# A change to a kernel

A Trainium2 kernel in raw Bass. Each change is traced through the code before it is run; then its result is given, and at the end why.

## The inputs

From the reference program:

~~~python
kernel_name = 'mk_flamingo_gated_d1_seqx_r4_4b00b1'
~~~

The reference program's inputs, by name, type and shape:

~~~text
x: float32 [8, 256, 512]
fside_S2_0: float32 [256]
ctx_2048: float32 [8, 256, 512]
g_xattn: float32 [1]
g_ffn: float32 [1]
L0_xattn_k: float32 [32, 512]
L0_ffn_router_w: float32 [512, 8]
L0_ffn_gate_w: float32 [8, 512, 1024]
L0_ffn_up_w: float32 [8, 512, 1024]
L0_ffn_down_w: float32 [8, 1024, 512]
~~~

## The kernel

This version passes the check below. Parts that the changes do not touch are left out, as marked.

~~~python
import concourse.bass as bass
from concourse import mybir
from contextlib import ExitStack
def flamingo_layer_kernel(
    nc: bass.Bass,
    x_rows: bass.AP,
    ctx_cols: bass.AP,
    skip: bass.AP,
    g_xattn: bass.AP,
    g_ffn: bass.AP,
    k: bass.AP,
    router_w: bass.AP,
    gate_w: bass.AP,
    up_w: bass.AP,
    down_w: bass.AP,
    out: bass.AP,
):
    f32 = mybir.dt.float32
    f32r = mybir.dt.float32r
    i32 = mybir.dt.int32
    ALU = mybir.AluOpType
    ACT = mybir.ActivationFunctionType
    AX = mybir.AxisListType.X
    P = 128
    G, _, L = x_rows.shape
    H = k.shape[0]
    J = 8
    NB = P // (2 * J)
    LB = L // P
    COL = NB * J * J
    E, _, I = gate_w.shape
    IB = I // P
    TILES = G + E - 1
    EPS = 1e-5
    NOBODY = 2 * G * P
    KPAD = P + L
    CH = 4
    CW = LB * I // CH
    MW = CH * CW
    kpad = nc.dram_tensor("kpad", [H, KPAD], f32)
    strips = nc.dram_tensor("strips", [H, P, L], f32)
    x2_dram = nc.dram_tensor("x2_dram", [G, P, L], f32)
    xn2_dram = nc.dram_tensor("xn2_dram", [G, P, L], f32)
    sorted_x = nc.dram_tensor("sorted_x", [TILES * P, L + 1], f32)
    base = (nc.sbuf_base + 31) // 32 * 32
    place = [base]
    def put(name, shape, dt=f32, at=None):
        size = 4
        for n in shape[1:]:
            size *= n
        size = (size + 31) // 32 * 32
        if at is None:
            at = place
        t = nc.alloc_sbuf_tensor_at(name, shape, dt, offset=at[0])
        at[0] += size
        return t
    ident = put("ident", [P, P])
    ones = put("ones", [P, P])
# ... lines 59 to 61 left out
    bounds = put("bounds", [P, G])
    iota_t = put("iota_t", [P, TILES])
    tanh_x = put("tanh_x", [P, 1])
    tanh_f = put("tanh_f", [P, 1])
    logits = put("logits", [P, G, E])
    pos = put("pos", [P, G], i32)
    tile_q = put("tile_q", [1, TILES], i32)
    load_e = put("load_e", [1, E], i32)
    end_q = put("end_q", [1, E], i32)
    mark_pool = put("mark_pool", [P, 3])
    mark_dve = put("mark_dve", [P, 1])
    stats = put("stats", [P, 6])
    mv1 = put("mv1", [P, 2])
    ve1 = put("ve1", [P, 1])
    sd1 = put("sd1", [P, 1])
    rs1 = put("rs1", [P, 1])
    mv2 = put("mv2", [P, 2])
    ve2 = put("ve2", [P, 1])
    sd2 = put("sd2", [P, 1])
    rs2 = put("rs2", [P, 1])
    raw = put("raw", [P, CH, CW])
# ... lines 83 to 136 left out
    ends = [put(f"ends{n}", [P, E], f32, rt) for n in range(4)]
# ... lines 138 to 144 left out
    sel_end = put("sel_end", [P, E], f32, rt)
    last_q = put("last_q", [P, E], f32, rt)
    past = put("past", [P, TILES, E], f32, rt)
    tq_f = put("tq_f", [P, TILES], f32, rt)
    ctx = ExitStack()
    with ctx:
        def sem(name):
            return ctx.enter_context(nc.semaphore(name))
        psum = [ctx.enter_context(nc.psum_tensor(f"bank{n}", [P, 512], f32)) for n in range(4)]
        pairs = [ctx.enter_context(nc.psum_tensor(f"pair{n}", [P, 1024], f32)) for n in range(2)]
        y_bank = psum
        v_bank = pairs[0][:, 0:512]
        att_bank = pairs[0][:, 512:1024]
        x2T_bank = pairs[1][:, 0:512]
        log_bank = pairs[1][:, 512:512 + E]
        s_const = sem("s_const")
        s_kzero = sem("s_kzero")
        s_kcopy = sem("s_kcopy")
        s_strip = [sem(f"s_strip{n}") for n in range(3)]
        s_zfill = sem("s_zfill")
        s_small = sem("s_small")
        s_tanh = sem("s_tanh")
        s_x = [sem(f"s_x{n}") for n in range(2)]
        s_c = [sem(f"s_c{n}") for n in range(2)]
        s_cK = [sem(f"s_cK{n}") for n in range(2)]
        s_r = [sem(f"s_r{n}") for n in range(2)]
        s_t = sem("s_t")
        s_x2st = [sem(f"s_x2st{n}") for n in range(2)]
# ... lines 173 to 203 left out
        def wait(eng, s, value):
            if isinstance(value, int) and value <= 0:
                return
            eng.wait_ge(s, value)
        def stages(eng, body):
            body(0, 0, 0)
            body(1, 1, 0)
            with eng.Fori(1, G // 2 - 1) as pair:
                body(2 * pair, 0, pair)
                body(2 * pair + 1, 1, pair)
            body(G - 2, 0, G // 2 - 1)
            body(G - 1, 1, G // 2 - 1)
        def blk(g, size=1):
            if isinstance(g, int):
                return slice(g * size, (g + 1) * size)
            return bass.ds(g * size, size)
        def known(g, test):
            return test(g) if isinstance(g, int) else True
        s_ready = [sem(f"s_ready_{n}") for n in ("gate", "up", "down")]
# ... lines 223 to 228 left out
        def raw_chunk(kind, c):
            return raw[:, c, :] if kind < 2 else raw[:, c, :].rearrange("p (k n) -> p k n", k=2)
        GATE, UP, DOWN = range(3)
        def load_matrix(eng, kind, e, before=None, q_before=0):
            for c in range(CH):
                if before is not None:
                    eng.wait_ge(s_ready[before], q_before * CH + (c + 1))
                eng.dma_start(raw_chunk(kind, c), weight_chunk(kind, e, c)).then_inc(s_wraw[c], 16)
        def slot_parts(kind, slot, c):
            if kind == 2:
                return down_hi[:, c * CW:(c + 1) * CW], down_lo[:, c * CW:(c + 1) * CW]
            w = gate if kind == 0 else up
            o = slot * 2 * MW + c * CW
            return w[:, o:o + CW], w[:, o + MW:o + MW + CW]
        with nc.Block() as block:
            @block.sync
            def _(eng):
                def rows(dram, g):
                    return dram[blk(g), :, :].rearrange("o p n -> (o p) n")
                def load_x(g, u, n):
                    wait(eng, s_xn, g - 1)
                    eng.dma_start(x_in[:, u, :], rows(x_rows, g)).then_inc(s_x[u], 16)
                def load_cK(g, u):
                    wait(eng, s_kv, 2 * (g - 1))
                    wait(eng, s_skip, g - 1)
                    eng.dma_start(cK[:, u, :], rows(ctx_cols, g)).then_inc(s_cK[u], 16)
                def load_cT(g, u):
                    wait(eng, s_p, (g - 1) * 2 * LB)
                    wait(eng, s_skp, g - 1)
                    eng.dma_start(cT[:, u, :], rows(ctx_cols, g)).then_inc(s_c[u], 16)
                def strip_of(g):
                    return bass.AP(kpad, 2 * g * KPAD + P, [[KPAD, 2], [-1, P], [1, L]])
                STRIP_PARTS = [range(1), range(1, G // 2), range(G // 2, G)]
                def make_strips(part):
                    for a in STRIP_PARTS[part]:
                        eng.dma_start(strips[2 * a:2 * a + 2, :, :], strip_of(a)).then_inc(s_strip[part], 16)
                def load_t(g):
                    wait(eng, s_thi, g)
                    wait(eng, s_tlo, g)
                    part = 2 if not isinstance(g, int) or g >= G // 2 else min(g, 1)
                    eng.wait_ge(s_strip[part], 16 * len(STRIP_PARTS[part]))
                    eng.dma_start(t_raw[:, :, :], strips[blk(g, 2), :, :].rearrange("h p n -> p h n"))\
                       .then_inc(s_t, 16)
                def store_x2(g, u):
                    eng.wait_ge(s_x2, g + 1)
                    eng.dma_start(rows(x2_dram, g), x_res[:, u, :]).then_inc(s_x2st[u], 16)
                def store_xn2(g):
                    eng.wait_ge(s_xn2, g + 1)
                    eng.dma_start(rows(xn2_dram, g), xn2[:, :]).then_inc(s_xnst, 16)
                def stage(g, u, n):
                    if known(g, lambda g: g < G - 2):
                        load_x(g + 2, u, n)
                    if known(g, lambda g: g < G - 1):
                        load_cK(g + 1, 1 - u)
                    load_cT(g, u)
                    if known(g, lambda g: g < G - 1):
                        load_t(g + 1)
                    if known(g, lambda g: g >= 2):
                        store_x2(g - 2, u)
                        store_xn2(g - 2)
                        eng.wait_ge(s_x2st[u], 16 * n)
                    eng.dma_start(x_res[:, u, :], rows(x_rows, g)).then_inc(s_r[u], 16)
                    if isinstance(g, int) and g == 0:
                        make_strips(2)
                    if isinstance(g, int) and g == G - 2:
                        eng.wait_ge(s_const, 2)
                        load_matrix(eng, GATE, 0)
                        for t in range(TILES):
                            eng.dma_start(sorted_x[t * P:(t + 1) * P, :], fill[:, :]).then_inc(s_zfill, 16)
                eng.dma_start(kpad[:, P:KPAD], k).then_inc(s_kcopy, 16)
                load_x(0, 0, 0)
                eng.wait_ge(s_const, 1)
                eng.dma_start(kpad[:, 0:P], fill[0:H, 0:P]).then_inc(s_kzero, 16)
                load_x(1, 1, 0)
                load_cK(0, 0)
                eng.wait_ge(s_kcopy, 16)
                eng.wait_ge(s_kzero, 16)
                make_strips(0)
                load_t(0)
                make_strips(1)
                eng.dma_start(tanh_x[:, :], bass.AP(g_xattn.tensor, 0, [[0, P], [1, 1]])).then_inc(s_small, 16)
                eng.dma_start(tanh_f[:, :], bass.AP(g_ffn.tensor, 0, [[0, P], [1, 1]])).then_inc(s_small, 16)
                eng.dma_start(skip_b[:, :], bass.AP(skip.tensor, 0, [[0, P], [1, G * 2 * J]])).then_inc(s_small, 16)
                eng.dma_start(router[:, :, :], router_w.rearrange("(b p) e -> p b e", p=P)).then_inc(s_small, 16)
                stages(eng, stage)
                for g in (G - 2, G - 1):
                    store_x2(g, g % 2)
                    store_xn2(g)
                for u in range(2):
                    eng.wait_ge(s_x2st[u], 16 * (G // 2))
                eng.wait_ge(s_xnst, 16 * G)
                eng.wait_ge(s_zfill, 16 * TILES)
            @block.gpsimd
            def _(eng):
                nc.gpsimd.memset(fill[:, 0:L], 0.0).then_inc(s_const, 1)
                nc.gpsimd.memset(fill[:, L:L + 1], float(NOBODY)).then_inc(s_const, 1)
                nc.gpsimd.memset(ident[:, :], 0.0).then_inc(s_const, 1)
                nc.gpsimd.memset(ones[:, :], 1.0).then_inc(s_const, 1)
                eng.wait_ge(s_const, 4)
                nc.gpsimd.affine_select(out=ident[:, :], in_=ident[:, :], compare_op=ALU.not_equal, fill=1.0,
                                        base=0, pattern=[[-1, P]], channel_multiplier=1).then_inc(s_const, 1)
# ... lines 330 to 334 left out
                def outer(g, u, n, hh):
                    h = 2 * g + hh
                    if hh == 0:
                        eng.wait_ge(s_vT, g + 1)
                        eng.wait_ge(s_cK[u], 16 * (n + 1))
                    wait(eng, s_khi, h - 1)
                    wait(eng, s_klo, h - 1)
                    v = vT[:, u, :].rearrange("p (a r) -> p a r", r=2 * J)[:, :, hh * J:(hh + 1) * J]
                    c = cK[:, u, :].rearrange("p (a r) -> p a r", r=2 * J)[:, :, hh * J:(hh + 1) * J]
                    nc.gpsimd.tensor_tensor(
                        kv[:, hh, :].rearrange("p (a i j) -> p a i j", i=J, j=J),
                        v.unsqueeze(3).broadcast_to([P, LB * NB, J, J]),
                        c.unsqueeze(2).broadcast_to([P, LB * NB, J, J]), ALU.mult).then_inc(s_kv, 1)
                def skip_first(g, u):
                    a = LB * NB
                    wait(eng, s_skw, g)
                    wait(eng, s_skip, g)
                    s_g = skip_b[:, blk(g, 2 * J)]
                    nc.gpsimd.tensor_tensor(
                        vc[:, :].rearrange("p (a r) -> p a r", r=2 * J),
                        vT[:, u, :].rearrange("p (a r) -> p a r", r=2 * J),
                        s_g.unsqueeze(1).broadcast_to([P, a, 2 * J]), ALU.mult).then_inc(s_skv, 1)
                    eng.wait_ge(s_skv, g + 1)
                    nc.gpsimd.tensor_tensor(vc[:, :], vc[:, :], cK[:, u, :], ALU.mult).then_inc(s_skip, 1)
                def skip_last(g, u, n):
                    eng.wait_ge(s_skw, g + 1)
                    eng.wait_ge(s_c[u], 16 * (n + 1))
                    wait(eng, s_att, g - 1)
                    nc.gpsimd.tensor_tensor(
                        prod[:, u, J, :].rearrange("p (a h j) -> p a h j", h=2, j=J),
                        cT[:, u, :].rearrange("p (a h j) -> p a h j", h=2, j=J),
                        skip_w[:, :, :].unsqueeze(3).broadcast_to([P, LB * NB, 2, J]), ALU.mult)\
                        .then_inc(s_skp, 1)
                def add_pairs(g, u, hh):
                    eng.wait_ge(s_p, (2 * g + hh + 1) * LB)
                    terms = prod[:, u, 0:J, :].rearrange("p i (a r) -> p i a r", r=2 * J)[:, :, :, hh * J:(hh + 1) * J]
                    nc.gpsimd.tensor_tensor(terms[:, 0:J // 2], terms[:, 0:J // 2], terms[:, J // 2:J], ALU.add)\
                        .then_inc(s_add, 1)
                def before_conv(g, u, n):
                    outer(g, u, n, 0)
                    skip_first(g, u)
                    outer(g, u, n, 1)
                def stage(g, u, n):
                    if known(g, lambda g: g >= 1):
                        add_pairs(g - 1, 1 - u, 1)
                    skip_last(g, u, n)
                    if known(g, lambda g: g < G - 1):
                        before_conv(g + 1, 1 - u, n + u)
                    add_pairs(g, u, 0)
                eng.wait_ge(s_small, 64)
                before_conv(0, 0, 0)
                stages(eng, stage)
                add_pairs(G - 1, 1, 1)
            @block.scalar
            def _(act):
                def root1(g):
                    act.wait_ge(s_var1, g + 1)
                    nc.scalar.activation(sd1[:, :], ve1[:, :], ACT.Sqrt).then_inc(s_sd1, 1)
                def strip_hi(g, u):
                    act.wait_ge(s_t, 16 * (g + 1))
                    wait(act, s_y, (g - 1) * 2 * LB)
                    nc.scalar.activation(t_hi[:, u, :, :], t_raw[:, :, :], ACT.Copy).then_inc(s_thi, 1)
                def v_out(g, u):
                    act.wait_ge(s_vtr, g + 1)
                    wait(act, s_kv, 2 * (g - 1))
                    wait(act, s_skip, g - 1)
                    nc.scalar.activation(vT[:, u, :], v_bank, ACT.Copy).then_inc(s_vT, 1)
                def kv_high(g, u, hh):
                    h = 2 * g + hh
                    act.wait_ge(s_kv, h + 1)
                    wait(act, s_y, (h - 3) * LB)
                    nc.scalar.activation(kv_hi[:, u, hh, :], kv[:, hh, :], ACT.Copy).then_inc(s_khi, 1)
                def logits_out(g):
                    act.wait_ge(s_log, g + 1)
                    nc.scalar.activation(logits[:, blk(g), :].rearrange("p o e -> p (o e)"), log_bank, ACT.Copy)\
                        .then_inc(s_logc, 1)
                def root2(g):
                    act.wait_ge(s_var2, g + 1)
                    nc.scalar.activation(sd2[:, :], ve2[:, :], ACT.Sqrt).then_inc(s_sd2, 1)
# ... lines 414 to 418 left out
                def stage(g, u, n):
                    more = known(g, lambda g: g < G - 1)
                    before = known(g, lambda g: g >= 1)
                    if known(g, lambda g: g < G - 2):
                        root1(g + 2)
                    if more:
                        kv_high(g + 1, 1 - u, 0)
                    if known(g, lambda g: g >= 2):
                        logits_out(g - 2)
                    if before:
                        root2(g - 1)
                    if more:
                        strip_hi(g + 1, 1 - u)
                        kv_high(g + 1, 1 - u, 1)
                    if known(g, lambda g: g < G - 2):
                        v_out(g + 2, u)
                    if before:
                        xn2T_out(g - 1)
# ... lines 437 to 441 left out
                kv_high(0, 0, 0)
                act.wait_ge(s_small, 64)
                nc.scalar.activation(tanh_x[:, :], tanh_x[:, :], ACT.Tanh).then_inc(s_tanh, 1)
                nc.scalar.activation(tanh_f[:, :], tanh_f[:, :], ACT.Tanh).then_inc(s_tanh, 1)
# ... lines 446 to 452 left out
            def _(dve):
                def norm_first(src, mv, ve, done, steps, g):
# ... lines 455 to 458 left out
                    dve.wait_ge(steps, 3 * g + 2)
                    nc.vector.tensor_scalar(ve[:, :], mv[:, 1:2], EPS, None, ALU.add).then_inc(done, 1)
                def norm_last(dst, src, mv, sd, rs, s_sd, done, steps, g):
                    dve.wait_ge(s_sd, g + 1)
# ... lines 463 to 466 left out
                def ln1(g, u, n):
                    dve.wait_ge(s_x[u], 16 * (n + 1))
                    norm_first(x_in[:, u, :], mv1, ve1, s_var1, s_ln1, g)
                    wait(dve, s_vtr, g)
                    norm_last(xn[:, :], x_in[:, u, :], mv1, sd1, rs1, s_sd1, s_xn, s_ln1, g)
                def strip_lo(g, u):
                    dve.wait_ge(s_thi, g + 1)
                    wait(dve, s_y, (g - 1) * 2 * LB)
                    nc.vector.tensor_tensor(t_lo[:, u, :, :], t_raw[:, :, :], t_hi[:, u, :, :].bitcast(f32),
                                            ALU.subtract).then_inc(s_tlo, 1)
                def kv_low(g, u, hh):
                    h = 2 * g + hh
                    dve.wait_ge(s_khi, h + 1)
                    wait(dve, s_y, (h - 3) * LB)
                    nc.vector.tensor_tensor(kv_lo[:, u, hh, :], kv[:, hh, :], kv_hi[:, u, hh, :].bitcast(f32),
                                            ALU.subtract).then_inc(s_klo, 1)
                def product(g, u, n, hh, lb):
                    h = 2 * g + hh
                    if hh == 0 and lb == 0:
                        dve.wait_ge(s_c[u], 16 * (n + 1))
                        wait(dve, s_att, g - 1)
                    dve.wait_ge(s_y, h * LB + lb + 1)
                    c = cT[:, u, lb * P:(lb + 1) * P].rearrange("p (b r) -> p b r", r=2 * J)
                    c = c[:, :, hh * J:(hh + 1) * J].unsqueeze(3).broadcast_to([P, NB, J, J])
                    dst = prod[:, u, 0:J, lb * P:(lb + 1) * P].rearrange("p i (b r) -> p b i r", r=2 * J)
                    nc.vector.tensor_tensor(dst[:, :, :, hh * J:(hh + 1) * J],
                                            y_bank[lb][:, :].rearrange("p (b i j) -> p b i j", i=J, j=J),
                                            c, ALU.mult).then_inc(s_p, 1)
                def residual(g, u, n):
                    dve.wait_ge(s_att, g + 1)
# ... lines 497 to 500 left out
                def ln2_first(g, u):
                    dve.wait_ge(s_x2, g + 1)
                    norm_first(x_res[:, u, :], mv2, ve2, s_var2, s_ln2, g)
                def ln2_last(g, u):
                    wait(dve, s_x2tr, g)
                    wait(dve, s_xnst, 16 * g)
                    norm_last(xn2[:, :], x_res[:, u, :], mv2, sd2, rs2, s_sd2, s_xn2, s_ln2, g)
                def skip_sum(g):
                    dve.wait_ge(s_skip, g + 1)
                    wait(dve, s_skp, g)
                    nc.vector.tensor_reduce(skip_w[:, :, :],
                                            vc[:, :].rearrange("p (a h i) -> p a h i", h=2, i=J), AX, ALU.add)\
                        .then_inc(s_skw, 1)
                def stage(g, u, n):
                    more = known(g, lambda g: g < G - 1)
                    before = known(g, lambda g: g >= 1)
                    product(g, u, n, 0, 0)
                    product(g, u, n, 0, 1)
                    if known(g, lambda g: g < G - 2):
                        ln1(g + 2, u, n + 1)
                    product(g, u, n, 0, 2)
                    if before:
                        residual(g - 1, 1 - u, n - 1 + u)
                        ln2_first(g - 1, 1 - u)
                    product(g, u, n, 0, 3)
                    if before:
                        ln2_last(g - 1, 1 - u)
                    if more:
                        kv_low(g + 1, 1 - u, 0)
                        strip_lo(g + 1, 1 - u)
                    product(g, u, n, 1, 0)
                    product(g, u, n, 1, 1)
                    if more:
                        skip_sum(g + 1)
                    product(g, u, n, 1, 2)
                    if more:
                        kv_low(g + 1, 1 - u, 1)
                    product(g, u, n, 1, 3)
                ln1(0, 0, 0)
                ln1(1, 1, 0)
                strip_lo(0, 0)
                kv_low(0, 0, 0)
                skip_sum(0)
                kv_low(0, 0, 1)
                dve.wait_ge(s_tanh, 2)
                stages(dve, stage)
                residual(G - 1, 1, G // 2 - 1)
# ... lines 548 to 550 left out
            def _(pe):
                def transposes(bank, src, done):
                    for b in range(LB):
                        last = nc.tensor.transpose(bank[:, b * P:(b + 1) * P], src[:, b * P:(b + 1) * P],
                                                   ident[:, :])
                    last.then_inc(done, 1)
                def v_in(g):
                    pe.wait_ge(s_xn, g + 1)
                    wait(pe, s_vT, g)
                    transposes(v_bank, xn, s_vtr)
                def conv(g, u, hh, blocks):
                    h = 2 * g + hh
                    for lb in blocks:
# ... lines 564 to 568 left out
                        for mb in range(lb + 1):
                            d = lb - mb
                            for n, (t, v) in enumerate(((t_hi, kv_hi), (t_hi, kv_lo), (t_lo, kv_hi))):
                                last = nc.tensor.matmul(
                                    y_bank[lb][:, :], t[:, u, hh, d * P:(d + 1) * P],
                                    v[:, u, hh, mb * COL:(mb + 1) * COL],
                                    start=(mb == 0 and n == 0), stop=(mb == lb and n == 2))
                        last.then_inc(s_y, 1)
                def logits_of(g):
                    pe.wait_ge(s_xn2T, g + 1)
                    wait(pe, s_logc, g)
                    for b in range(LB):
                        last = nc.tensor.matmul(log_bank, xn2T[:, b, :], router[:, b, :],
                                                start=(b == 0), stop=(b == LB - 1))
                    last.then_inc(s_log, 1)
                def sum_heads(g, u):
                    pe.wait_ge(s_add, 2 * (g + 1))
# ... lines 586 to 588 left out
                    for lb in range(LB):
                        for i in terms:
                            last = nc.tensor.matmul(att_bank[:, lb * P:(lb + 1) * P],
                                                    prod[:, u, i, lb * P:(lb + 1) * P], ident[:, :],
                                                    start=(i == 0), stop=(i == J), is_transpose=True)
                    last.then_inc(s_att, 1)
                def x2_in(g):
                    pe.wait_ge(s_xn2, g + 1)
                    wait(pe, s_xn2T, g)
                    transposes(x2T_bank, xn2, s_x2tr)
                def stage(g, u, n):
                    before = known(g, lambda g: g >= 1)
                    conv(g, u, 0, (0, 1, 2))
                    if known(g, lambda g: g >= 2):
                        logits_of(g - 2)
                    if before:
                        sum_heads(g - 1, 1 - u)
                    conv(g, u, 0, (3,))
                    conv(g, u, 1, (0, 1, 2))
                    if known(g, lambda g: g < G - 2):
                        v_in(g + 2)
                    if before:
                        x2_in(g - 1)
                    conv(g, u, 1, (3,))
# ... lines 613 to 628 left out
        with nc.Block() as block:
            @block.sync
            def _(eng):
                for n in range(4):
                    q = G // 4
                    eng.dma_start(xn_all[:, n * q:(n + 1) * q, 0:L],
                                  xn2_dram[n * q:(n + 1) * q, :, :].rearrange("g p n -> p g n")).then_inc(s_xall[n], 16)
                load_matrix(eng, UP, 0, GATE, 0)
                load_matrix(eng, DOWN, 0, UP, 0)
            @block.scalar
            def _(act):
                for kind in (GATE, UP):
                    for c in range(CH):
                        act.wait_ge(s_wraw[c], 16 * (kind + 1))
                        nc.scalar.activation(slot_parts(kind, 0, c)[0], raw[:, c, :], ACT.Copy).then_inc(s_whi, 1)
            @block.tensor
            def _(pe):
                pe.wait_ge(s_hot, 1)
                flat = hot[:, :, :].rearrange("p g e -> p (g e)")
                nc.tensor.matmul(psum[0][:, 0:G * E], upper[:, :], flat, start=True, stop=True)
                nc.tensor.matmul(psum[1][:, 0:G * E], ones[:, :], flat, start=True, stop=True).then_inc(s_cnt, 1)
            @block.vector
            def _(dve):
                done = [0]
                def step(instruction):
                    done[0] += 1
                    instruction.then_inc(s_rt, 1)
                    dve.wait_ge(s_rt, done[0])
                V = nc.vector
# ... lines 658 to 678 left out
                step(V.tensor_reduce(n_tiles[:, :], over[:, :, :], AX, ALU.add))
                step(V.tensor_scalar(n_tiles[:, 0:1], n_tiles[:, 0:1], 1.0, None, ALU.max))
                step(V.tensor_scalar(used[:, :], n_tiles[:, :], 0.0, None, ALU.is_gt))
                step(V.tensor_copy(ends[0][:, :], n_tiles[:, :]))
                step(V.tensor_copy(ranks[0][:, :], used[:, :]))
                for n, shift in enumerate((1, 2, 4)):
                    for s in (ends, ranks):
                        V.tensor_copy(s[n + 1][:, 0:shift], s[n][:, 0:shift])
                        step(V.tensor_tensor(s[n + 1][:, shift:E], s[n][:, shift:E], s[n][:, 0:E - shift], ALU.add))
                end_e, rank_e = ends[3], ranks[3]
                step(V.tensor_tensor(base_e[:, :], end_e[:, :], n_tiles[:, :], ALU.subtract))
                step(V.tensor_scalar(base_e[:, :], base_e[:, :], float(P), None, ALU.mult))
                step(V.tensor_tensor(dst[:, :, :], src[:, :, :], total[:, :, :], ALU.subtract))
                step(V.tensor_tensor(dst[:, :, :], psum[0][:, 0:G * E].rearrange("p (g e) -> p g e", e=E),
                                     dst[:, :, :], ALU.add))
                step(V.tensor_tensor(dst[:, :, :], dst[:, :, :], base_e[:, :].unsqueeze(1).broadcast_to(ge), ALU.add))
                step(V.tensor_tensor(dst[:, :, :], dst[:, :, :], hot[:, :, :], ALU.mult))
                step(V.tensor_reduce(pos_f[:, :], dst[:, :, :], AX, ALU.add))
                V.tensor_copy(pos[:, :], pos_f[:, :]).then_inc(s_pos, 1)
                ee = [P, E, E]
                step(V.tensor_scalar(last_q[:, :], iota_e[:, :], rank_e[:, E - 1:E], -1.0, ALU.subtract, ALU.is_ge))
                step(V.tensor_scalar(last_q[:, :], last_q[:, :], float(TILES), None, ALU.mult))
                step(V.tensor_scalar(rank_e[:, :], rank_e[:, :], -1.0, None, ALU.add))
                step(V.tensor_tensor(match[:, :, :], rank_e[:, :].unsqueeze(1).broadcast_to(ee),
                                     iota_e[:, :].unsqueeze(2).broadcast_to(ee), ALU.is_equal))
                step(V.tensor_tensor(match[:, :, :], match[:, :, :], used[:, :].unsqueeze(1).broadcast_to(ee),
                                     ALU.mult))
                step(V.tensor_tensor(match2[:, :, :], match[:, :, :], iota_e[:, :].unsqueeze(1).broadcast_to(ee),
                                     ALU.mult))
                step(V.tensor_reduce(sel_e[:, :], match2[:, :, :], AX, ALU.add))
                step(V.tensor_tensor(match2[:, :, :], match[:, :, :], end_e[:, :].unsqueeze(1).broadcast_to(ee),
                                     ALU.mult))
                step(V.tensor_reduce(sel_end[:, :], match2[:, :, :], AX, ALU.add))
                step(V.tensor_tensor(sel_end[:, :], sel_end[:, :], last_q[:, :], ALU.max))
                te = [P, TILES, E]
                step(V.tensor_tensor(past[:, :, :], iota_t[:, :].unsqueeze(2).broadcast_to(te),
                                     sel_end[:, :].unsqueeze(1).broadcast_to(te), ALU.is_ge))
                step(V.tensor_reduce(tq_f[:, :], past[:, :, :], AX, ALU.add))
                V.tensor_copy(load_e[:, :], sel_e[0:1, :])
                V.tensor_copy(end_q[:, :], sel_end[0:1, :])
                V.tensor_copy(tile_q[:, :], tq_f[0:1, :]).then_inc(s_tab, 1)
                for kind in (GATE, UP):
                    for c in range(CH):
                        hi, lo = slot_parts(kind, 0, c)
                        dve.wait_ge(s_whi, kind * CH + c + 1)
                        V.tensor_tensor(lo, raw[:, c, :], hi.bitcast(f32), ALU.subtract).then_inc(s_ready[kind], 1)
            @block.gpsimd
            def _(eng):
                nc.gpsimd.iota(xn_all[:, :, L:L + 1], pattern=[[P, G]], base=0, channel_multiplier=1,
                               allow_small_or_imprecise_dtypes=True).then_inc(s_num, 1)
                eng.wait_ge(s_num, 1)
                eng.wait_ge(s_pos, 1)
                for g in range(G):
                    if g % (G // 4) == 0:
                        eng.wait_ge(s_xall[g // (G // 4)], 16)
                    nc.gpsimd.indirect_dma_start(
                        out=sorted_x[:, :], out_offset=bass.IndirectOffsetOnAxis(ap=pos[:, g:g + 1], axis=0),
                        in_=xn_all[:, g, :], in_offset=None).then_inc(s_scat[g], 16)
                for g in range(G):
                    eng.wait_ge(s_scat[g], 16)
# ... lines 739 to 742 left out
        s_xs = sem("s_xs")
# ... lines 744 to 755 left out
        s_ys = sem("s_ys")
        s_next = sem("s_next")
        s_held = sem("s_held")
        s_ids = sem("s_ids")
        s_clean = sem("s_clean")
        s_x2s = sem("s_x2s")
        s_add = sem("s_add_y")
        s_out = sem("s_out")
        FIRST = 5
        def tiles(eng, body):
            body(0)
            with eng.Fori(1, TILES - 2) as t:
                body(t)
            body(TILES - 2)
            body(TILES - 1)
        def flat(t):
            return t[:, :, :].rearrange("p b t -> p (b t)")
        with nc.Block() as block:
            @block.sync
            def _(eng):
                def expert(q):
                    return eng.value_load(load_e[0:1, blk(q)], min_val=0, max_val=E - 1)
                second_e = expert(1)
                load_matrix(eng, GATE, second_e, DOWN, 0)
                load_matrix(eng, UP, second_e, GATE, 1)
                def load_three(q, before, q_before):
                    ahead = expert(q + 2)
                    load_matrix(eng, GATE, ahead, before, q_before)
                    load_matrix(eng, UP, ahead, GATE, q + 2)
                    load_matrix(eng, DOWN, expert(q + 1), UP, q + 2)
                load_three(0, UP, 1)
                with eng.Fori(1, E - 2) as q:
                    load_three(q, DOWN, q)
                load_matrix(eng, DOWN, expert(E - 1), DOWN, E - 2)
            @block.vector
            def _(dve):
                def split_matrix(kind, slot, count):
                    for c in range(CH):
                        hi, lo = slot_parts(kind, slot, c)
                        dve.wait_ge(s_wraw[c], (count + 1) * 16)
                        nc.vector.tensor_copy(hi, raw[:, c, :]).then_inc(s_whi, 1)
                        dve.wait_ge(s_whi, count * CH + (c + 1))
                        nc.vector.tensor_tensor(lo, raw[:, c, :], hi.bitcast(f32), ALU.subtract)\
                            .then_inc(s_ready[kind], 1)
                split_matrix(DOWN, 0, 2)
                split_matrix(GATE, 1, 3)
                split_matrix(UP, 1, 4)
                with dve.Fori(0, E // 2 - 1) as pair:
                    for u in range(2):
                        q = 2 * pair + u
                        end = dve.value_load(end_q[0:1, blk(q)], min_val=1, max_val=TILES)
                        dve.wait_ge(s_gate, end)
                        split_matrix(GATE, u, 3 * q + FIRST)
                        dve.wait_ge(s_up, end)
                        split_matrix(UP, u, 3 * q + (FIRST + 1))
                        dve.wait_ge(s_down, end)
                        split_matrix(DOWN, 0, 3 * q + (FIRST + 2))
                end = dve.value_load(end_q[0:1, E - 2:E - 1], min_val=1, max_val=TILES)
                dve.wait_ge(s_down, end)
                split_matrix(DOWN, 0, 3 * E - 1)
            @block.scalar
            def _(act):
                def load(t):
                    act.dma_start(xs[:, :], sorted_x[blk(t, P), :]).then_inc(s_xs, 16)
                def x_parts(t):
                    act.wait_ge(s_xtr, t + 1)
                    nc.scalar.activation(flat(xT_hi), x_bank[:, :], ACT.Copy)
                    wait(act, s_xlo, t)
                    nc.scalar.activation(xT_raw[:, :], x_bank[:, :], ACT.Copy).then_inc(s_xT, 1)
                def out_tile(t):
                    act.wait_ge(s_down, t + 1)
                    wait(act, s_out, 16 * t)
                    nc.scalar.activation(ys[:, :], out_bank[:, :], ACT.Copy, scale=tanh_f[:, 0:1]).then_inc(s_ys, 1)
                def tile(t):
                    act.wait_ge(s_gate, t + 1)
                    nc.scalar.activation(hid[:, :], gate_bank[:, :], ACT.Silu).then_inc(s_silu, 1)
                    act.wait_ge(s_up, t + 1)
                    wait(act, s_hlo, t)
                    nc.scalar.activation(mid[:, :], up_bank[:, :], ACT.Copy).then_inc(s_upc, 1)
                    if known(t, lambda t: t < TILES - 1):
                        x_parts(t + 1)
                    if known(t, lambda t: t > 0):
                        out_tile(t - 1)
                    if known(t, lambda t: t < TILES - 2):
                        act.wait_ge(s_next, t + 2)
                        load(t + 2)
                    act.wait_ge(s_htr, t + 1)
                    act.wait_ge(s_hid, t + 1)
                    for n in range(2):
                        nc.scalar.activation(hT_hi[:, n * LB:(n + 1) * LB, :].rearrange("p b t -> p (b t)"),
                                             h_bank[n][:, :], ACT.Copy)
                    for n in range(2):
                        last = nc.scalar.activation(mid[:, n * 512:(n + 1) * 512], h_bank[n][:, :], ACT.Copy)
                    last.then_inc(s_hT, 1)
                load(0)
                x_parts(0)
                act.wait_ge(s_next, 1)
                load(1)
                tiles(act, tile)
                out_tile(TILES - 1)
            @block.gpsimd
            def _(eng):
                one = ones[:, 0:1]
                def after(place, *waits):
                    for s, value in waits:
                        wait(eng, s, value)
                    nc.gpsimd.tensor_tensor(mark_pool[:, place:place + 1], one, one, ALU.mult)
                def low_x(t):
                    eng.wait_ge(s_xT, t + 1)
                    nc.gpsimd.tensor_tensor(flat(xT_lo), xT_raw[:, :], flat(xT_hi).bitcast(f32), ALU.subtract)\
                        .then_inc(s_xlo, 1)
                    wait(eng, s_held, t)
                    nc.gpsimd.tensor_tensor(id_next[:, :], xs[:, L:L + 1], one, ALU.mult).then_inc(s_next, 1)
                def out_rows(t):
                    eng.wait_ge(s_ys, t + 1)
                    eng.wait_ge(s_x2s, 16 * (t + 1))
                    nc.gpsimd.tensor_tensor(ys[:, :], ys[:, :], x2s[:, :], ALU.add).then_inc(s_add, 1)
                    after(0, (s_add, t + 1))
                    nc.gpsimd.indirect_dma_start(
                        out=out.rearrange("g p n -> (g p) n"),
                        out_offset=bass.IndirectOffsetOnAxis(ap=id_rows[:, 0:1], axis=0),
                        in_=ys[:, :], in_offset=None, bounds_check=G * P - 1, oob_is_err=False).then_inc(s_out, 16)
                def tile(t):
                    eng.wait_ge(s_next, t + 1)
                    nc.gpsimd.tensor_tensor(id_held[:, :], id_next[:, :], one, ALU.mult).then_inc(s_held, 1)
                    eng.wait_ge(s_silu, t + 1)
                    eng.wait_ge(s_upc, t + 1)
                    nc.gpsimd.tensor_tensor(hid[:, :], hid[:, :], mid[:, :], ALU.mult).then_inc(s_hid, 1)
                    if known(t, lambda t: t < TILES - 1):
                        low_x(t + 1)
                    if known(t, lambda t: t > 0):
                        out_rows(t - 1)
                    eng.wait_ge(s_hT, t + 1)
                    nc.gpsimd.tensor_tensor(flat(hT_lo), mid[:, :], flat(hT_hi).bitcast(f32), ALU.subtract)\
                        .then_inc(s_hlo, 1)
                    after(1, (s_held, t + 1), (s_out, 16 * t))
                    nc.gpsimd.tensor_copy(id_rows[:, :], id_held[:, :]).then_inc(s_ids, 1)
                    after(2, (s_ids, t + 1))
                    nc.gpsimd.indirect_dma_start(
                        out=x2s[:, :], out_offset=None, in_=x2_dram[:, :, :].rearrange("g p n -> (g p) n"),
                        in_offset=bass.IndirectOffsetOnAxis(ap=id_rows[:, 0:1], axis=0),
                        bounds_check=G * P - 1, oob_is_err=False).then_inc(s_x2s, 16)
                nc.gpsimd.memset(x2s[:, :], 0.0).then_inc(s_clean, 1)
                eng.wait_ge(s_clean, 1)
                low_x(0)
                tiles(eng, tile)
                out_rows(TILES - 1)
                eng.wait_ge(s_out, 16 * TILES)
            @block.tensor
            def _(pe):
                def expert_of(t):
                    return pe.value_load(tile_q[0:1, blk(t)], min_val=0, max_val=E - 1)
                def x_in_array(t):
                    pe.wait_ge(s_xs, 16 * (t + 1))
                    wait(pe, s_xT, t)
                    for b in range(LB):
                        last = nc.tensor.transpose(x_bank[:, b * P:(b + 1) * P], xs[:, b * P:(b + 1) * P],
                                                   ident[:, :])
                    last.then_inc(s_xtr, 1)
                def project(bank, weights, slot, done):
                    for half in range(I // 512):
                        for b in range(LB):
                            hi = slot * (2 * MW) + (b * I + half * 512)
                            lo = slot * (2 * MW) + (MW + b * I + half * 512)
                            for n, (a, o) in enumerate(((xT_hi, hi), (xT_hi, lo), (xT_lo, hi))):
                                last = nc.tensor.matmul(bank[:, half * 512:(half + 1) * 512], a[:, b, :],
                                                        weights[:, bass.ds(o, 512)],
                                                        start=(b == 0 and n == 0), stop=(b == LB - 1 and n == 2))
                    last.then_inc(done, 1)
                def down(t):
                    q = expert_of(t)
                    pe.wait_ge(s_hlo, t + 1)
                    wait(pe, s_ys, t)
                    for b in range(IB):
                        if b % 2 == 0:
                            pe.wait_ge(s_ready[DOWN], q * CH + (b // 2 + 1))
                        for n, (a, w) in enumerate(((hT_hi, down_hi), (hT_hi, down_lo), (hT_lo, down_hi))):
                            last = nc.tensor.matmul(out_bank[:, :], a[:, b, :], w[:, b * 512:(b + 1) * 512],
                                                    start=(b == 0 and n == 0), stop=(b == IB - 1 and n == 2))
                    last.then_inc(s_down, 1)
                def tile(t):
                    q = expert_of(t)
                    slot = q % 2
                    pe.wait_ge(s_xlo, t + 1)
                    wait(pe, s_silu, t)
                    pe.wait_ge(s_ready[GATE], (q + 1) * CH)
                    project(gate_bank, gate, slot, s_gate)
                    wait(pe, s_upc, t)
                    pe.wait_ge(s_ready[UP], (q + 1) * CH)
                    project(up_bank, up, slot, s_up)
                    if known(t, lambda t: t < TILES - 1):
                        x_in_array(t + 1)
                    if known(t, lambda t: t > 0):
                        down(t - 1)
                    pe.wait_ge(s_hid, t + 1)
                    wait(pe, s_hT, t)
                    for b in range(IB):
                        last = nc.tensor.transpose(h_bank[b // LB][:, (b % LB) * P:(b % LB + 1) * P],
                                                   hid[:, b * P:(b + 1) * P], ident[:, :])
                    last.then_inc(s_htr, 1)
                x_in_array(0)
                tiles(pe, tile)
                down(TILES - 1)
_NAMES = {
    "x_rows": "x", "ctx_cols": "ctx_2048", "skip": "fside_S2_0", "g_xattn": "g_xattn", "g_ffn": "g_ffn",
    "k": "L0_xattn_k", "router_w": "L0_ffn_router_w", "gate_w": "L0_ffn_gate_w", "up_w": "L0_ffn_up_w",
    "down_w": "L0_ffn_down_w",
}
def kernel(**inputs):
    import numpy as np
    import concourse.bacc as bacc
    from concourse import mybir as mb
    from concourse.bass_utils import run_bass_kernel_spmd
    nb, d, length = inputs["x"].shape
    groups = d // 16
    def by_group(a):
        a = np.asarray(a).reshape(nb, groups, 16, length).transpose(1, 0, 2, 3)
        return a.reshape(groups, nb * 16, length)
    arrays = {n: np.asarray(inputs[m]) for n, m in _NAMES.items()}
    arrays["x_rows"] = by_group(inputs["x"])
# ... lines 976 to 979 left out
    for name, a in arrays.items():
        arrays[name] = a = np.ascontiguousarray(a)
        args.append(nc.dram_tensor(name, a.shape, mb.dt.from_np(a.dtype), kind="ExternalInput").ap())
    args.append(nc.dram_tensor("out", arrays["x_rows"].shape, mb.dt.float32, kind="ExternalOutput").ap())
# ... lines 984 to 987 left out
~~~

## The check

Each version is built for the chip and then run in the instruction-level simulator with its race detector on. The run must end, and the outputs must be finite and agree with the reference within bounds. A version can fail by a data race, a semaphore race, a deadlock, NaN or inf, wrong values, a read of memory that it has not written, or a refusal by the build. The simulator fills memory that was never written with NaN and refuses most reads of bytes that still belong to an earlier tile. The race detector takes semaphore waits and drains, with what follows from them, as order. Queue order serves between TensorE's matmuls and transposes, except in the row-tile case below; on another engine it does not order a compute instruction's write after an earlier compute instruction's read, whatever the distance. It also counts as data races, when nothing orders them, two engines on one PSUM bank and 32-partition quadrant, reads included; two matmuls from different row tiles of one tiling mode into one bank and quadrant; and two Pool instructions in which different Q7 cores both read or both write the same 16 partitions, the cores being counted from each operand's start partition. A wait on an engine's compute instruction covers its earlier compute instructions. Most reads of SBUF or PSUM bytes last written under another tensor's name are refused, padding included.

## Change 1, to the kernel above

~~~diff
--- before.py
+++ after.py
@@ -41,7 +41,7 @@
     strips = nc.dram_tensor("strips", [H, P, L], f32)
     x2_dram = nc.dram_tensor("x2_dram", [G, P, L], f32)
     xn2_dram = nc.dram_tensor("xn2_dram", [G, P, L], f32)
-    sorted_x = nc.dram_tensor("sorted_x", [TILES * P, L + 1], f32)
+    sorted_x = nc.dram_tensor("sorted_x", [(TILES + 2) * P, L + 1], f32)
     base = (nc.sbuf_base + 31) // 32 * 32
     place = [base]
     def put(name, shape, dt=f32, at=None):
@@ -70,6 +70,7 @@
     end_q = put("end_q", [1, E], i32)
     mark_pool = put("mark_pool", [P, 3])
     mark_dve = put("mark_dve", [P, 1])
+    n_used = put("n_used", [1, 1], i32)
     stats = put("stats", [P, 6])
     mv1 = put("mv1", [P, 2])
     ve1 = put("ve1", [P, 1])
@@ -160,7 +161,7 @@
         s_const = sem("s_const")
         s_kzero = sem("s_kzero")
         s_kcopy = sem("s_kcopy")
-        s_strip = [sem(f"s_strip{n}") for n in range(3)]
+        s_strip = [sem(f"s_strip{n}") for n in range(4)]
         s_zfill = sem("s_zfill")
         s_small = sem("s_small")
         s_tanh = sem("s_tanh")
@@ -258,14 +259,14 @@
                     eng.dma_start(cT[:, u, :], rows(ctx_cols, g)).then_inc(s_c[u], 16)
                 def strip_of(g):
                     return bass.AP(kpad, 2 * g * KPAD + P, [[KPAD, 2], [-1, P], [1, L]])
-                STRIP_PARTS = [range(1), range(1, G // 2), range(G // 2, G)]
+                STRIP_PARTS = [range(1), range(1, 2), range(2, G // 2), range(G // 2, G)]
                 def make_strips(part):
                     for a in STRIP_PARTS[part]:
                         eng.dma_start(strips[2 * a:2 * a + 2, :, :], strip_of(a)).then_inc(s_strip[part], 16)
                 def load_t(g):
                     wait(eng, s_thi, g)
                     wait(eng, s_tlo, g)
-                    part = 2 if not isinstance(g, int) or g >= G // 2 else min(g, 1)
+                    part = 3 if not isinstance(g, int) or g >= G // 2 else min(g, 2)
                     eng.wait_ge(s_strip[part], 16 * len(STRIP_PARTS[part]))
                     eng.dma_start(t_raw[:, :, :], strips[blk(g, 2), :, :].rearrange("h p n -> p h n"))\
                        .then_inc(s_t, 16)
@@ -288,12 +289,12 @@
                         store_xn2(g - 2)
                         eng.wait_ge(s_x2st[u], 16 * n)
                     eng.dma_start(x_res[:, u, :], rows(x_rows, g)).then_inc(s_r[u], 16)
-                    if isinstance(g, int) and g == 0:
-                        make_strips(2)
+                    if isinstance(g, int) and g < 2:
+                        make_strips(2 + g)
                     if isinstance(g, int) and g == G - 2:
                         eng.wait_ge(s_const, 2)
                         load_matrix(eng, GATE, 0)
-                        for t in range(TILES):
+                        for t in range(TILES + 2):
                             eng.dma_start(sorted_x[t * P:(t + 1) * P, :], fill[:, :]).then_inc(s_zfill, 16)
                 eng.dma_start(kpad[:, P:KPAD], k).then_inc(s_kcopy, 16)
                 load_x(0, 0, 0)
@@ -305,11 +306,11 @@
                 eng.wait_ge(s_kzero, 16)
                 make_strips(0)
                 load_t(0)
-                make_strips(1)
                 eng.dma_start(tanh_x[:, :], bass.AP(g_xattn.tensor, 0, [[0, P], [1, 1]])).then_inc(s_small, 16)
                 eng.dma_start(tanh_f[:, :], bass.AP(g_ffn.tensor, 0, [[0, P], [1, 1]])).then_inc(s_small, 16)
                 eng.dma_start(skip_b[:, :], bass.AP(skip.tensor, 0, [[0, P], [1, G * 2 * J]])).then_inc(s_small, 16)
                 eng.dma_start(router[:, :, :], router_w.rearrange("(b p) e -> p b e", p=P)).then_inc(s_small, 16)
+                make_strips(1)
                 stages(eng, stage)
                 for g in (G - 2, G - 1):
                     store_x2(g, g % 2)
@@ -317,7 +318,7 @@
                 for u in range(2):
                     eng.wait_ge(s_x2st[u], 16 * (G // 2))
                 eng.wait_ge(s_xnst, 16 * G)
-                eng.wait_ge(s_zfill, 16 * TILES)
+                eng.wait_ge(s_zfill, 16 * (TILES + 2))
             @block.gpsimd
             def _(eng):
                 nc.gpsimd.memset(fill[:, 0:L], 0.0).then_inc(s_const, 1)
@@ -372,6 +373,8 @@
                         .then_inc(s_add, 1)
                 def before_conv(g, u, n):
                     outer(g, u, n, 0)
+                    if isinstance(g, int) and g == 0:
+                        eng.wait_ge(s_small, 64)
                     skip_first(g, u)
                     outer(g, u, n, 1)
                 def stage(g, u, n):
@@ -381,7 +384,6 @@
                     if known(g, lambda g: g < G - 1):
                         before_conv(g + 1, 1 - u, n + u)
                     add_pairs(g, u, 0)
-                eng.wait_ge(s_small, 64)
                 before_conv(0, 0, 0)
                 stages(eng, stage)
                 add_pairs(G - 1, 1, 1)
@@ -533,9 +535,9 @@
                     if more:
                         skip_sum(g + 1)
                     product(g, u, n, 1, 2)
+                    product(g, u, n, 1, 3)
                     if more:
                         kv_low(g + 1, 1 - u, 1)
-                    product(g, u, n, 1, 3)
                 ln1(0, 0, 0)
                 ln1(1, 1, 0)
                 strip_lo(0, 0)
@@ -697,7 +699,7 @@
                 V.tensor_copy(pos[:, :], pos_f[:, :]).then_inc(s_pos, 1)
                 ee = [P, E, E]
                 step(V.tensor_scalar(last_q[:, :], iota_e[:, :], rank_e[:, E - 1:E], -1.0, ALU.subtract, ALU.is_ge))
-                step(V.tensor_scalar(last_q[:, :], last_q[:, :], float(TILES), None, ALU.mult))
+                step(V.tensor_scalar(last_q[:, :], last_q[:, :], end_e[:, E - 1:E], None, ALU.mult))
                 step(V.tensor_scalar(rank_e[:, :], rank_e[:, :], -1.0, None, ALU.add))
                 step(V.tensor_tensor(match[:, :, :], rank_e[:, :].unsqueeze(1).broadcast_to(ee),
                                      iota_e[:, :].unsqueeze(2).broadcast_to(ee), ALU.is_equal))
@@ -716,6 +718,7 @@
                 step(V.tensor_reduce(tq_f[:, :], past[:, :, :], AX, ALU.add))
                 V.tensor_copy(load_e[:, :], sel_e[0:1, :])
                 V.tensor_copy(end_q[:, :], sel_end[0:1, :])
+                V.tensor_copy(n_used[:, :], end_e[0:1, E - 1:E])
                 V.tensor_copy(tile_q[:, :], tq_f[0:1, :]).then_inc(s_tab, 1)
                 for kind in (GATE, UP):
                     for c in range(CH):
@@ -763,11 +766,12 @@
         s_out = sem("s_out")
         FIRST = 5
         def tiles(eng, body):
+            in_use = eng.value_load(n_used[0:1, 0:1], min_val=1, max_val=TILES)
             body(0)
-            with eng.Fori(1, TILES - 2) as t:
-                body(t)
-            body(TILES - 2)
-            body(TILES - 1)
+            with eng.Fori(1, TILES) as t:
+                with eng.If(t < in_use):
+                    body(t)
+            return in_use - 1
         def flat(t):
             return t[:, :, :].rearrange("p b t -> p (b t)")
         with nc.Block() as block:
@@ -832,13 +836,11 @@
                     act.wait_ge(s_up, t + 1)
                     wait(act, s_hlo, t)
                     nc.scalar.activation(mid[:, :], up_bank[:, :], ACT.Copy).then_inc(s_upc, 1)
-                    if known(t, lambda t: t < TILES - 1):
-                        x_parts(t + 1)
+                    x_parts(t + 1)
                     if known(t, lambda t: t > 0):
                         out_tile(t - 1)
-                    if known(t, lambda t: t < TILES - 2):
-                        act.wait_ge(s_next, t + 2)
-                        load(t + 2)
+                    act.wait_ge(s_next, t + 2)
+                    load(t + 2)
                     act.wait_ge(s_htr, t + 1)
                     act.wait_ge(s_hid, t + 1)
                     for n in range(2):
@@ -851,8 +853,8 @@
                 x_parts(0)
                 act.wait_ge(s_next, 1)
                 load(1)
-                tiles(act, tile)
-                out_tile(TILES - 1)
+                last_tile = tiles(act, tile)
+                out_tile(last_tile)
             @block.gpsimd
             def _(eng):
                 one = ones[:, 0:1]
@@ -881,8 +883,7 @@
                     eng.wait_ge(s_silu, t + 1)
                     eng.wait_ge(s_upc, t + 1)
                     nc.gpsimd.tensor_tensor(hid[:, :], hid[:, :], mid[:, :], ALU.mult).then_inc(s_hid, 1)
-                    if known(t, lambda t: t < TILES - 1):
-                        low_x(t + 1)
+                    low_x(t + 1)
                     if known(t, lambda t: t > 0):
                         out_rows(t - 1)
                     eng.wait_ge(s_hT, t + 1)
@@ -898,9 +899,9 @@
                 nc.gpsimd.memset(x2s[:, :], 0.0).then_inc(s_clean, 1)
                 eng.wait_ge(s_clean, 1)
                 low_x(0)
-                tiles(eng, tile)
-                out_rows(TILES - 1)
-                eng.wait_ge(s_out, 16 * TILES)
+                last_tile = tiles(eng, tile)
+                out_rows(last_tile)
+                eng.wait_ge(s_out, 16 * (last_tile + 1))
             @block.tensor
             def _(pe):
                 def expert_of(t):
@@ -943,8 +944,7 @@
                     wait(pe, s_upc, t)
                     pe.wait_ge(s_ready[UP], (q + 1) * CH)
                     project(up_bank, up, slot, s_up)
-                    if known(t, lambda t: t < TILES - 1):
-                        x_in_array(t + 1)
+                    x_in_array(t + 1)
                     if known(t, lambda t: t > 0):
                         down(t - 1)
                     pe.wait_ge(s_hid, t + 1)
@@ -954,8 +954,8 @@
                                                    hid[:, b * P:(b + 1) * P], ident[:, :])
                     last.then_inc(s_htr, 1)
                 x_in_array(0)
-                tiles(pe, tile)
-                down(TILES - 1)
+                last_tile = tiles(pe, tile)
+                down(last_tile)
 _NAMES = {
     "x_rows": "x", "ctx_cols": "ctx_2048", "skip": "fside_S2_0", "g_xattn": "g_xattn", "g_ffn": "g_ffn",
     "k": "L0_xattn_k", "router_w": "L0_ffn_router_w", "gate_w": "L0_ffn_gate_w", "up_w": "L0_ffn_up_w",
~~~

### Trace

1. The hunks in order.
   - `sorted_x` grows to `(TILES + 2) * P` rows.
   - `n_used` [1,1] i32 is new.
   - `s_strip` goes from 3 to 4, with new `STRIP_PARTS` and a new `part` in `load_t`.
   - `make_strips(2 + g)` runs in stages 0 and 1, and the zero fill covers `TILES + 2` blocks.
   - `make_strips(1)` moves behind the four small loads, and the `s_zfill` wait grows.
   - Pool's `s_small` wait moves between `outer` and `skip_first`.
   - DVE's `kv_low(.., 1)` moves behind `product(.., 1, 3)`.
   - `last_q` is scaled by `end_e[:, E-1:E]`, and DVE writes `n_used`.
   - `tiles` becomes a loop to `TILES` with an `If`, returning `in_use - 1`.
   - ACT, Pool and PE lose their end guards and use `last_tile` in their tails.

2. Strips. Does `load_t` read a strip before it is made? `load_t(0)` waits on part 0. Stage 0 calls `load_t(1)`: part `min(1, 2)` = 1, 16, issued before the stages. Stage 1 calls `load_t(2)`: part 2, `16 * (G//2 - 2)`, issued at the end of stage 0. Register stages from `load_t(3)` on wait on part 3, issued at the end of stage 1. SP already waited in full for parts 0, 1 and 2, so strips 3 to G//2-1 are covered. Each semaphore is waited for at its full total, so no partial DMA count can satisfy one. Part 3 is issued before the first register wait, so there is no cycle.

3. Small loads. `outer(0, 0, 0, 0)` reads `vT` and `cK`, guarded by `s_vT` and `s_cK`; `skip_b` is first read in `skip_first(0, 0)`, just behind the moved wait. ACT keeps its own `s_small` wait before the tanh work. SP reaches the loads after `s_kcopy`, `s_kzero` and part 0, none of which needs Pool beyond `s_const`. Order and progress hold.

4. The DVE swap. Can `product(g, 1, 3)` now wait for something that needs `kv_low(g+1, 1)`? It needs `s_y` = (2g+2)·LB, from PE `conv(g, 1, (3,))`. In front of that stand `v_in(g+2)`, needing `ln1(g+2)` and `v_out(g+1)`, and `x2_in(g-1)`, needing `ln2_last(g-1)`: all earlier on DVE, or in ACT stage g-1. Pool first needs `s_klo` = 2g+4 at `outer(g+2, 1)` in its stage g+1, behind an `add_pairs(g, .., 1)` that itself waits for this product. For g=0 that is `s_p` = 2·LB, then `s_klo` = 4. The head of `conv` is left out; its next use of this low part is in group g+1. No printed wait closes a cycle. The overwrite guard of `kv_lo` stays `s_y >= (h-3)*LB`, which for h = 2g+3 is 2g·LB, the end of group g-1, the slot's last user.

5. The table. `last_q` is 1 where `iota_e - rank >= -1`, so from the last used slot on. Multiplied by `end_e[:, E-1:E]` it becomes the tile total N. The scalar is a [P,1] fp32 SBUF operand, legal on VectorE; its bytes come from a `step` long before, with a wait. The last used slot already ends at N, so entries for t < N of `tile_q` do not change. For t >= N an entry becomes E, outside `max_val=E - 1`. Is it ever loaded? `expert_of(t)` sits in `body(0)`, inside `If(t < in_use)` or takes `last_tile` = N-1, so never.

6. Range of N. Slot 0 is forced to at least 1. If expert 0 has rows, the sum of ceilings is at most G+E-1; if it has none, the other E-1 give at most G+E-2, plus 1. So 1 <= N <= TILES. `n_used` is written by DVE from `end_e[0:1, E-1:E]`, ahead of the `tile_q` copy with `s_tab`, and read in the next Block, as `load_e` and `end_q` are. An f32 to i32 copy of a small whole number is exact.

7. Expert waits. Unused slots now have end N rather than TILES. DVE waits `s_gate`, `s_up` and `s_down` >= N there. PE's counters reach N, N, and N after `down(last_tile)`. Does that `down` need a split held behind `s_down >= N`? With the last used slot ql, its DOWN split happens in iteration ql-1, behind end(ql-1) < N. So it does not. SP loads all E experts through `s_ready`, as DVE splits all of them, and the chain runs out.

8. Loop trips. Old `Fori(1, TILES - 2)` followed by bodies TILES-2 and TILES-1 shows an exclusive bound; new trips are 1 to TILES-1. At t = TILES-1, `load(t + 2)` reads rows to (TILES+2)·P, exactly the new size. Those rows are written from `fill`, with `s_zfill` waited for at 16·(TILES+2). Blocks N and N+1 hold zeros and NOBODY, not NaN.

9. Tail with N=1. ACT: `load(0)`, `x_parts(0)`, `s_next >= 1`, `load(1)`. Tile 0: PE `x_in_array(1)` waits `s_xs` 32 (met by `load(1)`) and `s_xT` 1. ACT `x_parts(1)` waits `s_xtr` 2 and `s_xlo` 1. Pool `low_x(1)` waits `s_xT` 2 and `s_held` 1, giving `s_next` 2, which ACT needs before `load(2)`. Then the hidden transposes, `s_hT`, `s_hlo` and the gather follow. After the loop, `down(0)` gives `s_down` 1, `out_tile(0)` gives `s_ys` 1, and `out_rows(0)` waits `s_x2s` 16 and gives `s_out` 16. The final wait is 16·(0+1). Register waits for value 0 are met at once. At a middle N the numbers shift by N-1.

10. Overwrites by the extra prefetch. `x_parts(N)` overwrites `xT_hi` after ACT waited for `s_gate` N and `s_up` N, so both projections have read it. `low_x(N)` overwrites `xT_lo` after `s_upc` N. `load(N+1)` overwrites `xs` after `s_xtr` N+1 and `s_next` N+1, covering the PE and Pool readers. `x_bank` is guarded by `s_xT` N. Each holds.

11. One loose end: `load(N + 1)` is a DMA on `s_xs` whose count 16(N+2) nobody waits for. Nothing reads or writes `xs` afterwards, and no later wait uses `s_xs`. At most one load is in flight, since the previous one was consumed through `s_xtr`. No access pairs with it. Whether leaving the semaphore context adds a clear is not printed; the Trainium skill does not say.

12. Outputs. Every token's position is below N·P, so tiles 0 to N-1 scatter every row of `out`; the dropped tiles held only NOBODY ids, which `bounds_check` discards. Growth in SBUF is 32 bytes, and the full sum cannot be formed from the printed lines.

13. Weighing. The riskiest new access is the prefetch past the last used tile, closed by the fill of `TILES + 2` blocks with its full `s_zfill` wait. Remaining doubt lies in the unawaited final load and the builder's handling of `If` inside `Fori`. No printed line yields a race, cycle or wrong value, so the forecast is a pass.

Verdict before the run: it passes the check (chance of passing: 80 in 100).

### Result

The version failed with a semaphore race.

~~~text
SemaphoreRace: The program ends on core 0 but no engine of the core is ordered after these semaphore increments. Wait for each on core 0 before the program ends (a plain Pool drain also waits for Pool's own DMAs):
  semaphore $184 s_xs: Activation (I-2881) (incremented it to 336)
~~~

## Trying a fix

Step 11 found it: `load(N + 1)` raises `s_xs` to 16(N+2) and no wait counts that. The message's 336 is 16·21, so N = 19. ACT, which issues the load and holds `last_tile`, has to wait for 16·(`last_tile` + 3) at its end.

~~~diff
--- before.py
+++ after.py
@@ -856,4 +856,5 @@
                 last_tile = tiles(act, tile)
                 out_tile(last_tile)
+                act.wait_ge(s_xs, 16 * (last_tile + 3))
             @block.gpsimd
             def _(eng):
~~~

The loads are `load(0)`, `load(1)` and one per tile, N+2 in all, so the wait is for their exact total. The last DMA needs nothing further to land, and `out_tile(last_tile)` already stands ahead, so no cycle arises. The final `s_xlo` stands before an `s_next` increment that ACT waits for, and `s_x2s` and `s_out` are awaited in full. What is left is a second end-of-program fault that the first hid, or wrong values. Chance of passing: 88 in 100.

The patched version ran through, but was refused by a rule of the check.

~~~text
negative_wait: it waits on a semaphore against a negative constant, or a register that may be negative, for which a chip waits for ever: leave such a wait out: ['Activation_tmp_2895', 'PE_tmp_3509']
~~~

### A second try, on top of the first

The first fault is gone: the `s_xs` message does not return, and a second fault that it hid now shows. The names are temporaries of ACT and PE. Likely they are the two tail waits on `in_use - 1` unshifted: `wait(act, s_out, 16 * t)` in `out_tile(last_tile)` and `wait(pe, s_ys, t)` in `down(last_tile)`. The change made `last_tile` a register, which the check apparently does not bound at zero. Pool's tail waits add one and are not named. Both orders exist otherwise. Pool's tile t waits for `s_out` 16t before it raises `s_ids` to t+1, so ACT can wait for that. `s_hlo` t+1 follows `s_hT` t+1, which ACT raises behind `out_tile(t - 1)`, so PE's `s_ys` wait is redundant.

~~~diff
--- before.py
+++ after.py
@@ -829,5 +829,5 @@
                 def out_tile(t):
                     act.wait_ge(s_down, t + 1)
-                    wait(act, s_out, 16 * t)
+                    act.wait_ge(s_ids, t + 1)
                     nc.scalar.activation(ys[:, :], out_bank[:, :], ACT.Copy, scale=tanh_f[:, 0:1]).then_inc(s_ys, 1)
                 def tile(t):
@@ -928,5 +928,4 @@
                     q = expert_of(t)
                     pe.wait_ge(s_hlo, t + 1)
-                    wait(pe, s_ys, t)
                     for b in range(IB):
                         if b % 2 == 0:
~~~

Both tail operands are now t+1, at least 1. `s_ids` t+1 needs only `s_hT` t+1, from ACT's earlier tile, and the scatter of t-1, so no cycle forms, N=1 included. The `ys` and `out_bank` overwrites stay ordered through Pool. The risks are that the flagged registers are others, or that the detector misses one of these indirect orders. Since exactly one ACT and one PE wait fit the message, both seem small. Chance of passing: 86 in 100.

The patched version passed the check.

The run confirms that the full `s_xs` wait and the two rewritten waits pass together, on no chip; it tested neither rewrite alone. The patch cures the leftover load. The two rewritten waits cure nothing that a chip would meet: they only free the check from bounding `last_tile`. The new `s_ids` wait orders slightly more than needed: in every tile ACT's copy into `ys` also follows Pool's mark and its copy into `id_rows`. The prefetch and the loop over used tiles are kept.

## Why change 1 failed

Two rules decide the case, both given by the check's messages. Before the program ends, some engine of the core has to be ordered after the semaphore increments, here those of a DMA. In the original kernel `if known(t, lambda t: t < TILES - 2)` stopped the loads at `load(TILES - 1)`, and `x_in_array(TILES - 1)` waited for that one.

The second rule refuses a wait whose register may be negative. The original tails passed the constant `TILES - 1`.

At run time `last_tile` is never negative, since N is at least 1. The refused waits would therefore not have hung a chip. Harm from the leftover load on a chip is unclear, as no chip run is shown.

The trace in hindsight. Step 11 went wrong. It had the exact instruction and count, then closed the point because nothing touches `xs` afterwards. That tests only for a data race. The check lists a semaphore race apart from it, and the printed code shows the discipline: SP ends its first Block with waits on `s_x2st`, `s_xnst` and `s_zfill`, and Pool ends with one on `s_out`. Step 13 repeated the point as a mere doubt, and its claim that no printed line yields a race is false for this reason.

Step 9 took register waits for value 0 as met at once. That is true at run time, but it did not ask whether the check could bound `in_use - 1` at zero. The patched version avoids the question: `s_ids` at t+1 stands in for `s_out` at 16t, and the order that `s_ys` gave already follows from `s_hlo`.

The counts of steps 8, 9 and 10 hold on recount.

To carry over. When a change removes an end guard from a prefetch, compare the DMA increments issued with the highest value any engine waits for; a completion that no engine is ordered after fails this check even when nobody uses its data. When a constant tail index becomes a register, look also at each wait whose count is computed from it, for the check may refuse one whose count it cannot show to be zero or more.
